# A change to a kernel

A Trainium2 kernel in raw Bass. Each change is traced through the code before it is run; then its result is given, and at the end why.

## The inputs

From the reference program:

~~~python
kernel_name = 'mk_decoder_postln_d2_seqx_r8_db8e00'
~~~

The reference program's inputs, by name, type and shape:

~~~text
x: float32 [8, 256, 128]
ctx_1024: float32 [8, 256, 128]
mask_Bx1xSxS2_if1: int32 [8, 1, 256, 256]
L0_attn_Wq: float32 [128, 128]
L0_attn_Wk: float32 [128, 128]
L0_attn_Wv: float32 [128, 128]
L0_attn_Wo: float32 [128, 128]
L0_ffn_w_router: float32 [128]
L0_ffn_W_qkv: float32 [384, 128]
L0_ffn_W_out: float32 [128, 128]
L0_ffn_g1: float32 [128]
L0_ffn_g2: float32 [128]
L0_ffn_W1: float32 [341, 128]
L0_ffn_W2: float32 [341, 128]
L0_ffn_W3: float32 [128, 341]
L1_attn_wq: float32 [128, 128]
L1_attn_bq: float32 [128]
L1_attn_wk: float32 [128, 128]
L1_attn_bk: float32 [128]
L1_attn_wv: float32 [128, 128]
L1_attn_bv: float32 [128]
L1_attn_wo: float32 [128, 128]
L1_attn_bo: float32 [128]
L1_attn_wfq: float32 [128, 128]
L1_attn_bfq: float32 [128]
L1_attn_wfg: float32 [128, 128]
L1_attn_bfg: float32 [128]
L1_attn_up: float32 [16, 1, 8]
L1_attn_uz: float32 [16, 1, 8]
L1_xattn_Wv: float32 [128, 128]
L1_xattn_Wk: float32 [128, 128]
L1_xattn_Wq: float32 [128, 128]
L1_xattn_Wo: float32 [128, 128]
L1_xattn_bo: float32 [128]
L1_ffn_router_w: float32 [8, 128]
L1_ffn_router_b: float32 [8]
L1_ffn_gate_w: float32 [8, 512, 128]
L1_ffn_up_w: float32 [8, 512, 128]
L1_ffn_down_w: float32 [8, 128, 512]
~~~

## The kernel

This version passes the check below. Parts that the changes do not touch are left out, as marked.

~~~python
from contextlib import ExitStack
import numpy as np
import concourse.bass as bass
from concourse import mybir
F32 = mybir.dt.float32
BF16 = mybir.dt.bfloat16
I32 = mybir.dt.int32
U32 = mybir.dt.uint32
ALU = mybir.AluOpType
ACT = mybir.ActivationFunctionType
AX_X = mybir.AxisListType.X
P = 128
# ... lines 13 to 16 left out
S = 256
T = B * S
NT = T // P
CH = 512
TC = CH // P
NC = T // CH
SCALE = float(DH) ** -0.5
EPS = 1e-5
PARTS = 6
# ... lines 26 to 31 stand in the diff
NPARTS = 4
SEL = 64
F0 = 341
EX = 8
FE = 512
class Batch:
    def __init__(self, c, i=None):
# ... lines 39 to 44 left out
        self.sem, self.base = sem, base
    def at(self, n):
        return self.sem, self.base + n
# ... lines 48 to 60 left out
class Split:
    def __init__(self, g, name, jobs, values, nchunks):
        self.g, self.jobs, self.values, self.nchunks = g, jobs, values, nchunks
        self.has_pe = [j for j in jobs if j["kind"] != "sbuf"]
        kinds = [j["kind"] for j in jobs]
        n, n_v, n_rope = len(jobs), nchunks if values else 0, kinds.count("rope")
        self.projected = g.shared_sem("split_projected", len(self.has_pe))
        self.turned = g.shared_sem("split_turned", n_rope)
        self.rotated = g.shared_sem("split_rotated", n_rope)
# ... lines 70 to 75 left out
        self.kept = g.shared_sem("split_kept", kinds.count("keep"))
        self.written = [g.shared_sem(f"split_written{i}", 48 * len(jobs[i::NPARTS])) for i in range(NPARTS)]
        for n, j in enumerate(self.has_pe):
            j["n_pe"] = n
        for n, j in enumerate(j for j in jobs if j["kind"] == "keep"):
            j["n_keep"] = n
        self.nbuf = 2 if n_rope else 4
    def bank(self, job):
        return 4 // self.nbuf * (job["n_pe"] % self.nbuf)
    def turn(self, n, i):
        return self.g.CX[:, (n % 2 * 2 + i) * TC:(n % 2 * 2 + i + 1) * TC, :].rearrange("p n d -> p (n d)")
    def tensor(self, pe, ready):
        g, nc = self.g, self.g.nc
        per = len(self.jobs) // self.nchunks
        for c in range(self.nchunks):
            ready(c)
            for j in self.jobs[c * per:(c + 1) * per]:
                if j["kind"] == "sbuf":
                    continue
                n, b = j["n_pe"], self.bank(j)
                if n >= self.nbuf:
                    before = self.has_pe[n - self.nbuf]
                    if before["kind"] == "rope":
                        pe.wait_ge(*self.turned.at(before["n_pe"] + 1))
                    elif before["kind"] == "keep":
                        pe.wait_ge(*self.kept.at(before["n_keep"] + 1))
                    else:
                        pe.wait_ge(*self.r1_ready.at(self.jobs.index(before) + 1))
                for i, w in enumerate(j["w"]):
                    last = nc.tensor.matmul(g.bank[b + i][:, :], w, j["src"], start=True, stop=True)
                last.then_inc(self.projected.sem, 1)
            if self.values:
                w, src, bias = self.values
                if c >= 1:
                    pe.wait_ge(*self.v_ready.at(c))
                if bias is not None:
                    nc.tensor.matmul(g.bank[4][:, :].rearrange("p (t d) -> p t d", t=TC), g.ones_row[0:1, :],
                                     bias.unsqueeze(1).to_broadcast([1, TC, D]), start=True, stop=False)
                for t in range(TC):
                    last = nc.tensor.matmul(g.bank[4][:, t * P:(t + 1) * P], src[:, (c * TC + t) * P:(c * TC + t + 1) * P],
                                            w, start=bias is None, stop=bias is None or t == TC - 1)
                last.then_inc(self.v_projected.sem, 1)
    def scalar(self, act, ready=None):
        g, nc = self.g, self.g.nc
        per = len(self.jobs) // self.nchunks
        def first_part(n):
            j = self.jobs[n]
# ... lines 123 to 127 left out
            src = j.get("src")
            if j["kind"] == "rope":
                act.wait_ge(*self.rotated.at(j["n_pe"] + 1))
                src = g.fbuf[n % 2][:, :]
            elif j["kind"] == "psum":
                act.wait_ge(*self.projected.at(j["n_pe"] + 1))
                src = g.bank[self.bank(j)][:, :]
            elif j["kind"] == "keep":
                act.wait_ge(*self.projected.at(j["n_pe"] + 1))
                nc.scalar.activation(j["keep"], g.bank[self.bank(j)][:, :], ACT.Identity,
                                     bias=j["bias"]).then_inc(self.kept.sem, 1)
                act.wait_ge(*self.kept.at(j["n_keep"] + 1))
                src = j["keep"]
            if j["kind"] == "psum" and j.get("bias") is not None:
                nc.scalar.activation(s1, src, ACT.Identity, bias=j["bias"]).then_inc(self.s1_ready.sem, 1)
            else:
                nc.scalar.copy(s1, src).then_inc(self.s1_ready.sem, 1)
# ... lines 145 to 147 left out
        for n in range(len(self.jobs) + 1):
            if n < len(self.jobs):
                first_part(n)
            if n >= 1:
                second_part(n - 1)
            if self.values and n % per == 0 and n >= per:
                c = n // per - 1
                act.wait_ge(*self.v_projected.at(c + 1))
                nc.scalar.copy(g.V[:, c * TC:(c + 1) * TC, :], g.bank[4][:, :].rearrange("p (t d) -> p t d", t=TC))\
# ... lines 157 to 179 stand in the diff
            s1 = g.parts[n % NPARTS][:, 0, :]
            if j["kind"] == "psum" and j.get("bias") is not None:
                ins = nc.vector.scalar_tensor_tensor(g.rbuf[n % 2][:, :], src, j["bias"], s1, ALU.add, ALU.subtract)
# ... lines 183 to 188 stand in the diff
            if n < len(self.jobs) and self.jobs[n]["kind"] == "rope":
                pool.wait_ge(*self.turned.at(self.jobs[n]["n_pe"] + 1))
                if n >= 2:
                    pool.wait_ge(*self.r1_ready.at(n - 1))
                nc.gpsimd.tensor_tensor(g.fbuf[n % 2][:, :], self.turn(n, 0), self.turn(n, 1), ALU.add)\
                  .then_inc(self.rotated.sem, 1)
# ... lines 195 to 199 left out
    def sync(self, sp, first_loads):
        g = self.g
        per = len(self.jobs) // self.nchunks
        for n, j in enumerate(self.jobs):
            c = n // per
            s = g.parts[n % NPARTS]
            rows = j["to"].rearrange("(r d) h t -> (d h) r t", d=DH)[:, :, c * CH:(c + 1) * CH]
            sp.wait_ge(*self.s3_ready.at(n + 1))
            first = 0
            for k in (3, 2, 1):
                part = s[:, 3 - k, :].unsqueeze(1).to_broadcast([P, k, CH]) if j["query"] else s[:, 0:k, :]
# ... lines 211 to 213 left out
            if n == min(NPARTS, len(self.jobs)) - 1:
# ... lines 215 to 217 left out
    def wait_written(self, eng):
        for i in range(NPARTS):
            uses = len(self.jobs[i::NPARTS])
            if uses:
                eng.wait_ge(*self.written[i].at(48 * uses))
class Core:
# ... lines 224 to 263 left out
    def bias_for(self, b, transposed):
        g = self.g
        if self.bias == "batch":
            if transposed:
                return g.mask_k[:, bass.ts(b.no, 2 * S)]
            return g.mask_q[:, bass.ts(b.no, 2 * S)]
        return self.bias[1 if transposed else 0]
    def tensor(self, pe, ready):
# ... lines 272 to 274 left out
        def scores(b, u):
# ... lines 276 to 279 left out
            for hh in range(2):
# ... lines 281 to 285 left out
                for kt in range(nqt):
                    lo, n = self.queries[kt]
                    last = nc.tensor.matmul(bank[:, self.offset[kt]:self.offset[kt] + n],
                                            g.K6[b.par][:, h, kt * P:(kt + 1) * P], g.Q6[b.par][:, h, lo:lo + n],
                                            start=self.bias is None, stop=self.bias is None or kt == nqt - 1)
            last.then_inc(self.st_ready.sem, 1)
        def maxima(b, pair, qt, v):
# ... lines 293 to 298 left out
            if self.bias is not None:
                bias = self.bias_for(b, False)[:, qt * nqt * P:qt * nqt * P + kw]
                nc.tensor.matmul(bank, g.ident_bf[:, :], bias.unsqueeze(1).to_broadcast([P, 2, kw]), start=True, stop=False)
            for a in range(2):
                h = 2 * pair + a
                last = nc.tensor.matmul(bank[:, a, :], g.Q6[b.par][0:MROW, h, qt * P:(qt + 1) * P],
                                        g.K6[b.par][0:MROW, h, 0:kw], start=self.bias is None,
# ... lines 306 to 406 left out
    def vector(self, dve):
# ... lines 408 to 410 left out
        def parts_of_m(b, half):
# ... lines 412 to 416 left out
            t.done(nc.vector.tensor_scalar(hi, m, -1.0, None, ALU.mult))
            nc.vector.scalar_tensor_tensor(lo, m, -1.0, hi, ALU.mult, ALU.subtract).then_inc(self.mb_ready.sem, 1)
        def context(b, qt):
# ... lines 420 to 422 left out
            nc.vector.tensor_tensor(g.CX[:, bass.ds(b.no * nqt + qt, 1), :].rearrange("p o (d h) -> p (o h) d", d=DH),
                                    sums[:, :, 0:DH],
                                    g.rsum[:, :].unsqueeze(2).to_broadcast([P, H, DH]), ALU.mult)\
# ... lines 426 to 466 left out
    def load(self, sp, b, half, rows, which="qkx"):
        g = self.g
        hs, w = slice(8 * half, 8 * half + 8), self.nqt * P
        to = {"q": g.Q6[b.par][0:ROWS, hs, 0:w], "k": g.K6[b.par][0:ROWS, hs, 0:w],
              "x": g.Q6[b.par][XROW:XROW + self.xrows, hs, 0:w]}
        for n, src in zip("qkx", rows):
            if n in which:
                sp.dma_start(to[n], src[:, hs, bass.ts(b.no, w)]).then_inc(self.feat[b.par][half].sem, 16)
    def first_loads(self, sp, rows, which="qkx"):
# ... lines 476 to 478 left out
    def sync(self, sp, rows):
        g = self.g
        w = self.nqt * P
        def m_rows(b, half):
            sp.wait_ge(*self.mts_done.at(b.no * 2 + half + 1))
            for part in range(2):
                sp.dma_start(g.Q6[b.par][MROW + part:MROW + part + 1, 8 * half:8 * half + 8, 0:w],
# ... lines 486 to 498 left out
def rsqrt(g, t, out, v, scratch, n):
    nc = g.nc
    out, v, sq = out[:, 0:n], v[:, 0:n], scratch[:, 0:n]
    t.done(nc.vector.tensor_scalar(out.bitcast(I32), v.bitcast(I32), -0.5, float(0x5F3759DF), ALU.mult, ALU.add))
    for _ in range(3):
        t.done(nc.vector.scalar_tensor_tensor(sq, out, -0.5, out, ALU.mult, ALU.mult))
        t.done(nc.vector.tensor_tensor(sq, sq, v, ALU.mult))
        t.done(nc.vector.scalar_tensor_tensor(out, sq, 1.5, out, ALU.add, ALU.mult))
# ... lines 507 to 510 left out
        last = nc.vector.bn_stats(g.stats[:, i, :], tiles[i])
    t.done(last)
    for i in range(n):
        last = nc.vector.bn_aggr(g.meanvar[:, i, :], g.stats[:, i, :])
# ... lines 515 to 517 left out
def layernorm(g, t, y, out):
    moments(g, t, [y[:, i, :] for i in range(y.shape[1])], g.rstd)
    for i in range(y.shape[1]):
        last = g.nc.vector.tensor_scalar(out[:, i, :], y[:, i, :], g.meanvar[:, i, 0:1], g.rstd[:, i:i + 1],
                                         ALU.subtract, ALU.mult)
    return last
MOMENTS_CHAIN = 3 + 10
class Post:
# ... lines 526 to 529 left out
    def __init__(self, g, name, core, w=None, bias=None, scatter=None, add=None):
        self.g, self.w, self.bias, self.core, self.scatter = g, w, bias, core, scatter
# ... lines 532 to 537 left out
        self.turned = g.shared_sem("post_turned", n)
        self.ct_ready = g.shared_sem("post_ct_ready", n)
        self.projected = g.shared_sem("post_projected", n)
# ... lines 541 to 547 left out
        self.Y = [y[:, :].rearrange("p (t d) -> p t d", t=TC) for y in (*g.turn, *g.fbuf)]
    def run(self, kind, eng, place):
        if place != "after":
            place = (place[0] - self.core.nb, place[1])
        pieces = {"T": self.turn, "C": self.copy, "P": self.project, "A": self.add,
                  "M": self.take_moments, "N": self.norm, "R": self.turn_x,
                  "Q": self.copy_x, "S": self.scatter}
        for piece in self.places.get(place, "").split():
            if piece[0] in self.WHERE[kind] and not (piece[0] in "TCP" and self.w is None):
                pieces[piece[0]](eng, int(piece[1]))
    def turn(self, pe, c):
        g, nc = self.g, self.g.nc
        pe.wait_ge(*self.core.cx_done.at((c + 1) * TC))
        if c == 0:
            pe.wait_ge(*self.core.mx_done.at(NT * H // 2))
        else:
            pe.wait_ge(*self.ct_ready.at(c))
        for t in range(TC):
            last = nc.tensor.transpose(g.bank[4][:, t * P:(t + 1) * P], g.CX[:, c * TC + t, :], g.ident[:, :])
        last.then_inc(self.turned.sem, 1)
    def copy(self, act, c):
        g, nc = self.g, self.g.nc
        act.wait_ge(*self.turned.at(c + 1))
        if c >= 2:
            act.wait_ge(*self.projected.at(c - 1))
        nc.scalar.copy(g.CXT[:, c % 2, :], g.bank[4][:, :]).then_inc(self.ct_ready.sem, 1)
    def project(self, pe, c):
# ... lines 575 to 578 left out
        if self.bias is not None:
            nc.tensor.matmul(g.bank[5][:, :].rearrange("p (t d) -> p t d", t=TC), g.ones_row[0:1, :],
                             self.bias.unsqueeze(1).to_broadcast([1, TC, D]), start=True, stop=False)
# ... lines 582 to 584 left out
        last.then_inc(self.projected.sem, 1)
    def add(self, dve, c):
        g, nc = self.g, self.g.nc
        if self.w is not None:
            dve.wait_ge(*self.projected.at(c + 1))
# ... lines 590 to 594 left out
    def take_moments(self, dve, k):
# ... lines 596 to 599 left out
        nc.vector.scalar_tensor_tensor(g.offset[k][:, :], g.meanvar[:, :, 0], -1.0, g.scale[k][:, :], ALU.mult, ALU.mult)\
# ... lines 601 to 619 left out
    def copy_x(self, act, c):
        g, nc = self.g, self.g.nc
        act.wait_ge(*self.xt_turned.at(c + 1))
        nc.scalar.copy(g.XT[:, c * CH:(c + 1) * CH], g.bank[7][:, :]).then_inc(self.xt_ready.sem, 1)
class Depths:
    NP = B // 2
    FC = [(0, P), (P, P), (2 * P, F0 - 2 * P)]
    def __init__(self, g, name):
# ... lines 628 to 657 left out
        free = [buf[:, :, :].rearrange("p a b -> p (a b)") for buf in g.PT]
# ... lines 659 to 664 left out
        self.HT = sb("HT", [P, CH])
# ... lines 666 to 668 left out
    def select_tensor(self, pe, ready):
        g, nc = self.g, self.g.nc
        for c in range(NC):
            ready(c)
            nc.tensor.matmul(g.bank[c][:, :], g.router[:, :], g.XT[:, c * CH:(c + 1) * CH], start=True, stop=True)\
# ... lines 674 to 703 left out
    def rms(self, t, x, out):
        g, nc = self.g, self.g.nc
        for p in range(self.NP):
            last = nc.vector.scalar_tensor_tensor(self.junk2[:, p, :], x[:, p, :], 1.0, x[:, p, :], ALU.mult, ALU.mult,
                                                  accum_out=self.ss[:, p:p + 1])
        t.done(last)
        t.done(nc.vector.tensor_scalar(g.var[:, 0:self.NP], self.ss[:, :], 1.0 / D, 1e-6, ALU.mult, ALU.add))
        rsqrt(g, t, g.rstd, g.var, g.square, self.NP)
        for p in range(self.NP):
            last = nc.vector.tensor_scalar(out[:, p, :], x[:, p, :], g.rstd[:, p:p + 1], None, ALU.mult)
        return last
    def select_vector(self, dve):
# ... lines 716 to 720 left out
        junk = lambda n: halves[n // 8][:, n % 8 * S:(n % 8 + 1) * S]
        row = lambda n: g.bank[n // TC][:, n % TC // 2 * S:(n % TC // 2 + 1) * S]
        for c in range(NC):
            dve.wait_ge(*self.scored.at(c + 1))
            for n in range(c * TC, (c + 1) * TC):
                last = nc.vector.scalar_tensor_tensor(junk_own[:, n, :], row(n)[:, n % 2 * P:(n % 2 + 1) * P], 1.0,
                                                      g.ident[:, :], ALU.mult, ALU.mult, accum_out=self.scol[:, n:n + 1])
# ... lines 728 to 732 left out
        for n in range(NT):
            last = nc.vector.scalar_tensor_tensor(junk(n), row(n), self.scol[:, n:n + 1], g.earlier[:, n % 2, :],
                                                  ALU.is_equal, ALU.mult, accum_out=self.ties[:, n:n + 1])
        t.done(last)
        t.done(nc.vector.tensor_tensor(self.rank[:, :], self.above[:, :], self.ties[:, :], ALU.add))
        rank = self.rank[:, :].rearrange("p (b k) -> p k b", k=2).unsqueeze(3)
        for k in range(2):
            last = nc.vector.tensor_tensor(self.G[:, k, :, :], g.iota[:, 0:SEL].unsqueeze(1).to_broadcast([P, B, SEL]),
                                           rank[:, k, :, :].to_broadcast([P, B, SEL]), ALU.is_equal)
# ... lines 742 to 806 left out
    def feed_vector(self, dve):
# ... lines 808 to 814 left out
        for n, (lo, w) in enumerate(self.FC):
# ... lines 816 to 818 left out
            nc.vector.scalar_tensor_tensor(self.U[0:w, n, :], self.TH[0:w, n, :], 0.5, g.bank[2 * n + 1][0:w, :],
                                           ALU.mult, ALU.mult).then_inc(self.mixed.sem, 1)
# ... lines 821 to 823 left out
class Gauss:
    def __init__(self, g, name):
# ... lines 826 to 834 left out
        self.turned = g.sem(f"{name}_turned")
# ... lines 836 to 853 left out
    def tensor(self, pe):
# ... lines 855 to 857 left out
        for c in range(NC):
            if c >= 1:
                pe.wait_ge(*self.c_ready.at(c))
            nc.tensor.matmul(g.bank[6][:, :], g.w("a1_fq"), self.MQ[:, c * CH:(c + 1) * CH], start=True, stop=True)\
# ... lines 862 to 869 left out
        for n in range(NT):
# ... lines 871 to 873 left out
            if n % 8 == 7:
                last.then_inc(self.turned.sem, 1)
    def scalar(self, act):
        g, nc = self.g, self.g.nc
        for c in range(NC):
# ... lines 879 to 882 left out
            for k in range(2):
                b = 2 * c + k
                last = nc.scalar.activation(self.C[:, c % 2, k * S:(k + 1) * S], g.bank[6][:, k * S:(k + 1) * S], ACT.Tanh,
# ... lines 886 to 891 left out
        for n in range(2):
            act.wait_ge(*self.turned.at(n + 1))
            nc.scalar.copy(self.AR[:, n * 8 * P:(n + 1) * 8 * P], g.bank[5 + n].bitcast(BF16)[0:6 * H, :])\
              .then_inc(self.copied.sem, 1)
    def vector(self, dve, kept):
# ... lines 897 to 899 left out
        nc.vector.reduce_sum(self.glo[:, :], self.MQ[:, :].rearrange("p (b s) -> p b s", s=S), axis=AX_X)\
          .then_inc(self.summed.sem, 1)
        dve.wait_ge(*self.global_.at(1))
        t.done(nc.vector.tensor_scalar(self.cbias[:, :], g.bank[5][:, 0:B], 1.0 / S, g.col("a1_bfq"), ALU.mult, ALU.add))
# ... lines 904 to 907 left out
        t.done(nc.vector.scalar_tensor_tensor(a, self.ez[:, :, :], -2.0 / (S * S * SCALE), self.ez[:, :, :],
                                              ALU.mult, ALU.mult))
        t.done(nc.vector.scalar_tensor_tensor(b, a, -float(S), self.tp[:, :, :], ALU.mult, ALU.mult))
        for part in range(3):
            src = ab if part == 0 else self.rem
            for m in range(2):
                last = nc.vector.tensor_copy(self.XR[:, :, 3 * m + part, :], src[:, m, :, :])
# ... lines 915 to 918 left out
            for m in range(2):
                last = nc.vector.tensor_tensor(self.rem[:, m, :, :], src[:, m, :, :], self.XR[:, :, 3 * m + part, :],
# ... lines 921 to 927 left out
class Mask:
    def __init__(self, g):
        self.g = g
        self.loaded, self.made, self.turned, self.copied = (g.sem(f"mask_{w}") for w in ("loaded", "made", "turned", "copied"))
    def sync(self, sp):
        g = self.g
        for i in range(2):
            sp.dma_start(g.PT[i][:, :, :].rearrange("p a b -> p (a b)").bitcast(I32).rearrange("p (n k) -> p n k", k=S),
                         g.io["mask"].rearrange("(n p) k -> p n k", p=P)[:, 8 * i:8 * i + 8, :]).then_inc(self.loaded.sem, 16)
    def vector(self, dve):
        g, nc = self.g, self.g.nc
        dve.wait_ge(*self.loaded.at(32))
        for i in range(2):
            nc.vector.tensor_scalar(g.mask_q[:, i * 8 * S:(i + 1) * 8 * S],
                                    g.PT[i][:, :, :].rearrange("p a b -> p (a b)").bitcast(I32), 0.0, NEG_MASK,
                                    ALU.is_equal, ALU.mult).then_inc(self.made.sem, 1)
    def tensor(self, pe):
        g, nc = self.g, self.g.nc
        for i in range(4):
            pe.wait_ge(*self.made.at(i // 2 + 1))
            bank = g.bank[4 + i].bitcast(BF16)
            for n in range(8):
                b, kt, qt = 2 * i + n // 4, n // 2 % 2, n % 2
                last = nc.tensor.transpose(bank[:, n * P:(n + 1) * P],
                                           g.mask_q[:, b * 2 * S + qt * S + kt * P:b * 2 * S + qt * S + kt * P + P],
                                           g.ident_bf[:, :])
            last.then_inc(self.turned.sem, 1)
    def scalar(self, act):
        g, nc = self.g, self.g.nc
        for i in range(4):
            act.wait_ge(*self.turned.at(i + 1))
            nc.scalar.copy(g.mask_k[:, i * 4 * S:(i + 1) * 4 * S], g.bank[4 + i].bitcast(BF16)).then_inc(self.copied.sem, 1)
class Router:
# ... lines 961 to 977 left out
        bank = g.bank[0][:, 0:NT * EX].rearrange("p (n e) -> p n e", e=EX)
# ... lines 979 to 987 left out
    def vector(self, dve):
        g, nc = self.g, self.g.nc
        t = Tally(dve, self.chain)
        wide = lambda ap: ap.unsqueeze(2).to_broadcast([P, NT, EX])
        rows = lambda ap: ap.unsqueeze(1).to_broadcast([P, NT, EX])
        L, W1, W2 = self.L[:, :, :], self.W1[:, :, :], self.W2[:, :, :]
        dve.wait_ge(*self.logits.at(1))
        bank = g.bank[0][:, 0:NT * EX].rearrange("p (n e) -> p n e", e=EX)
        t.done(nc.vector.tensor_tensor(L, bank, rows(g.router_b[:, :]), ALU.add))
        for m, out in ((self.m1, self.first), (self.m2, self.second)):
            t.done(nc.vector.reduce_max(m[:, :], L, axis=AX_X))
            t.done(nc.vector.tensor_tensor(W1, L, wide(m[:, :]), ALU.is_equal))
            t.done(nc.vector.tensor_tensor(W1, W1, rows(g.descending[:, :]), ALU.mult))
            t.done(nc.vector.reduce_max(self.d[:, :], W1, axis=AX_X))
            t.done(nc.vector.tensor_tensor(out[:, :, :], W1, wide(self.d[:, :]), ALU.is_equal))
            if m is self.m1:
                t.done(nc.vector.tensor_scalar(W2, self.first[:, :, :], -1e30, None, ALU.mult))
# ... lines 1005 to 1009 left out
        nc.vector.tensor_tensor(self.gate[:, 1, :], self.d[:, :], self.gate[:, 0, :], ALU.mult)\
          .then_inc(self.routed.sem, 1)
class Experts:
    BLOCKS = 2 * T // P + EX
    FT = FE // P
    def __init__(self, g, router, xs, ys):
# ... lines 1016 to 1020 left out
        self.table = g.sem("experts_table")
# ... lines 1022 to 1025 left out
        self.turned = g.sem("experts_turned")
# ... lines 1027 to 1041 left out
        self.both = sb("experts_both", [P, NT, EX], BF16)
# ... lines 1043 to 1047 left out
        self.before = sb("experts_before", [P, EX, EX])
# ... lines 1049 to 1067 left out
    def place_tensor(self, pe):
        g, nc = self.g, self.g.nc
        both = self.both
        pe.wait_ge(*self.chosen.at(1))
        bank = g.bank[1][:, 0:NT * EX].rearrange("p (n e) -> p n e", e=EX)
        nc.tensor.matmul(bank, g.upper_bf[:, :], both[:, :, :], start=True, stop=False)
        for n in range(NT - 1):
            nc.tensor.matmul(bank[:, n + 1:NT, :], g.ones_bf[:, :],
                             both[:, n:n + 1, :].to_broadcast([P, NT - 1 - n, EX]), start=False, stop=n == NT - 2)
# ... lines 1077 to 1079 left out
    def place_vector(self, dve):
# ... lines 1081 to 1087 left out
        bank = g.bank[1][:, 0:NT * EX].rearrange("p (n e) -> p n e", e=EX)
        n_full = T // P
        t.done(nc.vector.tensor_tensor(self.full[:, :, :], g.bank[2][:, 0:EX].unsqueeze(2).to_broadcast([P, EX, n_full]),
                                       g.multiples[:, :].unsqueeze(1).to_broadcast([P, EX, n_full]), ALU.is_gt))
        t.done(nc.vector.reduce_sum(self.nblocks[:, :], self.full[:, :, :], axis=AX_X))
        t.done(nc.vector.tensor_tensor(self.before[:, :, :], self.nblocks[:, :].unsqueeze(1).to_broadcast([P, EX, EX]),
                                       g.up_to[:, :, :], ALU.mult))
        t.done(nc.vector.reduce_sum(self.until[:, :], self.before[:, :, :], axis=AX_X))
        t.done(nc.vector.tensor_tensor(self.shift[:, :], self.until[:, :], self.nblocks[:, :], ALU.subtract))
        t.done(nc.vector.tensor_scalar(self.shift[:, :], self.shift[:, :], float(P), None, ALU.mult))
        t.done(nc.vector.tensor_tensor(self.place[:, :, :], bank, self.shift[:, :].unsqueeze(1).to_broadcast([P, NT, EX]),
                                       ALU.add))
        for k, work in enumerate((r.W1, r.W2)):
            last = nc.vector.tensor_tensor(work[:, :, :], self.place[:, :, :], chosen[k][:, :, :], ALU.mult)
        t.done(last)
        for k, work in enumerate((r.W1, r.W2)):
# ... lines 1104 to 1106 left out
        t.done(nc.vector.tensor_tensor(self.passed[:, :, :], self.until[0:1, :].unsqueeze(1).to_broadcast([1, self.BLOCKS, EX]),
                                       g.iota[0:1, 0:self.BLOCKS].unsqueeze(2).to_broadcast([1, self.BLOCKS, EX]), ALU.is_le))
        t.done(nc.vector.reduce_sum(self.lookup[:, :], self.passed[:, :, :], axis=AX_X))
        t.done(nc.vector.tensor_scalar(self.lookup[:, :], self.lookup[:, :], float(EX - 1), None, ALU.min))
        nc.vector.tensor_copy(self.lookup_int[:, :], self.lookup[:, :]).then_inc(self.table.sem, 1)
# ... lines 1112 to 1139 left out
    def sync(self, sp, out):
# ... lines 1141 to 1147 left out
        def step(j, i):
            if self.block(j + 2, i) and (i is not None or j + 2 < self.BLOCKS):
                sp.wait_ge(*self.turned.at(Batch(j, i).no + 1))
# ... lines 1151 to 1162 left out
    def tensor(self, pe):
        g, nc = self.g, self.g.nc
        def turn_x(b):
# ... lines 1166 to 1168 left out
            nc.tensor.transpose(g.bank[7][:, 0:P], self.xb[b.par], g.ident[:, :]).then_inc(self.turned.sem, 1)
# ... lines 1170 to 1216 left out
        pe.wait_ge(*self.table.at(1))
# ... lines 1218 to 1222 left out
    def scalar(self, act):
        g, nc = self.g, self.g.nc
        def copy_x(b):
            act.wait_ge(*self.turned.at(b.no + 1))
# ... lines 1227 to 1229 left out
        def step(j, i):
            b, before, after = self.block(j, i), self.block(j - 1, i), self.block(j + 1, i)
            if b:
# ... lines 1233 to 1235 left out
                nc.scalar.activation(g.fbuf[b.par][:, :], g.bank[b.par], ACT.Tanh, scale=0.5).then_inc(self.tanh.sem, 1)
# ... lines 1237 to 1246 left out
    def vector(self, dve):
        g, nc, r, t = self.g, self.g.nc, self.router, self.t
        def step(j, i):
            b, before = self.block(j, i), self.block(j - 1, i)
            if b:
# ... lines 1252 to 1254 left out
                nc.vector.scalar_tensor_tensor(g.turn[b.par][:, :], g.fbuf[b.par][:, :], 1.0, g.bank[b.par],
                                               ALU.add, ALU.mult).then_inc(self.halved.sem, 1)
            if b:
# ... lines 1258 to 1261 left out
                nc.vector.scalar_tensor_tensor(self.hid[b.par][:, :], g.turn[b.par][:, :], 0.5, g.bank[2 + b.par],
                                               ALU.mult, ALU.mult).then_inc(self.mixed.sem, 1)
# ... lines 1264 to 1269 left out
        for c in range(NC):
            dve.wait_ge(*self.gathered[c].at(16 * 2 * TC))
            x = g.X[:, c * TC:(c + 1) * TC, :]
            for k, y in enumerate((g.V, g.CX)):
                for n in range(c * TC, (c + 1) * TC):
                    last = nc.vector.scalar_tensor_tensor(g.X[:, n, :], y[:, n, :], r.gate[:, k, n:n + 1], g.X[:, n, :],
                                                          ALU.mult, ALU.add)
                t.done(last)
            layernorm(g, t, x, x).then_inc(self.normed.sem, 1)
    def gather(self, pool):
# ... lines 1280 to 1282 left out
        for n in range(NT):
            for k, y in enumerate((g.V, g.CX)):
# ... lines 1285 to 1292 left out
class Globals:
# ... lines 1294 to 1296 left out
    def sem(self, name):
        return Signal(self.ctx.enter_context(self.nc.semaphore(name)), 0)
# ... lines 1299 to 1301 left out
        sem, base = self.shared[name]
# ... lines 1303 to 1306 left out
    def allocate(self):
# ... lines 1308 to 1315 left out
        self.CXT = sb("CXT", [P, 2, CH])
        self.BIG = sb("BIG", [P, 3 * EX * FE])
        big = [self.BIG[:, i * H * S // 2:(i + 1) * H * S // 2] for i in range(6)]
        self.Q6 = [b.bitcast(BF16).rearrange("p (h s) -> p h s", h=H) for b in big[0:2]]
        self.K6 = [b.bitcast(BF16).rearrange("p (h s) -> p h s", h=H) for b in big[2:4]]
        self.PT = [b.rearrange("p (h q) -> p h q", h=4) for b in big[4:6]]
        self.VA = [sb(f"VA_{i}", [P, 2, H, PVW]) for i in range(2)]
        self.OT = [sb(f"OT_{i}", [P, 4, S]) for i in range(2)]
        self.MS = sb("MS", [P, 2, H])
        self.MB = [sb(f"MB_{i}", [P, 2, 16], BF16) for i in range(2)]
        self.MT = [sb(f"MT_{i}", [16, S], BF16) for i in range(2)]
        self.rsum = sb("rsum", [P, H])
        self.fbuf = [sb(f"fbuf{i}", [P, CH]) for i in range(2)]
        self.rbuf = [sb(f"rbuf{i}", [P, CH]) for i in range(2)]
        self.turn = [sb(f"turn{i}", [P, CH]) for i in range(2)]
        self.parts = [sb(f"parts{i}", [P, 3, CH], BF16) for i in range(NPARTS)]
# ... lines 1332 to 1341 left out
        self.cos = sb("cos", [P, S])
        self.sin = sb("sin", [P, S])
# ... lines 1344 to 1347 left out
        self.causal_q = sb("causal_q", [P, 2 * S], BF16)
        self.causal_k = sb("causal_k", [P, 2 * S], BF16)
        PS = self.ctx.enter_context(nc.psum_tensor("PS", [P, 8, CH], F32))
        self.bank = [PS[:, i, :] for i in range(8)]
        self.bank2 = [PS[:, 2 * i:2 * i + 2, :] for i in range(2)]
        self.aux_bf = PS[:, 7, :].bitcast(BF16)
        self.mask_q = sb("mask_q", [P, B * 2 * S], BF16)
        self.mask_k = sb("mask_k", [P, B * 2 * S], BF16)
# ... lines 1356 to 1358 left out
        self.earlier = sb("earlier", [P, 2, S])
# ... lines 1360 to 1377 left out
def program(nc, io, out):
    with ExitStack() as ctx:
        g = Globals(nc, ctx, io)
        g.allocate()
        sem = g.sem
        dram = lambda name, shape, dt: nc.dram_tensor(name, shape, dt, kind="Internal").ap()
        rows_q = [dram(f"rows_q{i}", (ROWS, H, T), BF16) for i in range(2)]
        rows_k = [dram(f"rows_k{i}", (ROWS, H, T), BF16) for i in range(2)]
        rows_x = dram("rows_x", (9, H, T), BF16)
        mask = Mask(g)
# ... lines 1388 to 1394 stand in the diff
        xt, ctxt = chunks(g.XT[:, :]), chunks(g.CTXT[:, :])
        jobs = []
        for c in range(NC):
            for wa, wb, to in (("a0_qa", "a0_qb", rows_q[0]), ("a0_ka", "a0_kb", rows_k[0])):
                jobs.append(dict(kind="rope", w=[g.w(wa), g.w(wb)], src=xt[c], to=to, query=to is rows_q[0]))
        split_a0 = Split(g, "sa0", jobs, (g.w("a0_v"), g.XT, None), NC)
        core_a0 = Core(g, "ca0", B, 2)
        post_a0 = Post(g, "pa0", core_a0, g.w("a0_o"))
        jobs = []
        for c in range(NC):
            jobs.append(dict(kind="sbuf", src=xt[c], to=rows_q[1], query=True))
            jobs.append(dict(kind="sbuf", src=ctxt[c], to=rows_k[1], query=False))
        split_x0 = Split(g, "sx0", jobs, None, NC)
# ... lines 1408 to 1410 left out
        jobs = [dict(kind="psum", w=[g.w("f0_q")], src=depths.HT[:, :], to=rows_q[0], query=True),
                dict(kind="psum", w=[g.w("f0_k")], src=depths.HT[:, :], to=rows_k[0], query=False)]
        split_f0 = Split(g, "sf0", jobs, (g.w("f0_v"), depths.HT, None), 1)
        core_f0 = Core(g, "cf0", depths.NP, 1, bias=(g.depth_q[:, :], g.depth_k[:, :]))
        gauss = Gauss(g, "ga1")
        jobs = []
        for c in range(NC):
            jobs.append(dict(kind="keep", w=[g.w("a1_q")], src=xt[c], bias=g.col("a1_bq"),
                             keep=gauss.MQ[:, c * CH:(c + 1) * CH], to=rows_q[1], query=True))
            jobs.append(dict(kind="psum", w=[g.w("a1_k")], src=xt[c], bias=g.col("a1_bk"), to=rows_k[1], query=False))
        split_a1 = Split(g, "sa1", jobs, (g.w("a1_v"), g.XT, g.row("a1_bv")), NC)
        core_a1 = Core(g, "ca1", B, 2, xrows=9)
        post_a1 = Post(g, "pa1", core_a1, g.w("a1_o"), g.row("a1_bo"))
        jobs = []
        for c in range(NC):
            jobs.append(dict(kind="psum", w=[g.w("x1_q")], src=xt[c], to=rows_q[0], query=True))
            jobs.append(dict(kind="psum", w=[g.w("x1_k")], src=ctxt[c], to=rows_k[0], query=False))
        split_x1 = Split(g, "sx1", jobs, (g.w("x1_v"), g.CTXT, None), NC)
# ... lines 1429 to 1433 left out
        def const_rows_in(sp, n):
            for i in range(2):
                sp.dma_start(g.K6[i][XROW:XROW + 16, :, :], io["k_extra"][n % 3]).then_inc(const_rows[n].sem, 16)
# ... lines 1437 to 1439 left out
        def _(sp):
            n_a0 = WEIGHTS.index("a0_o")
            sp.dma_start(g.W[:, 0:n_a0, :], io["weights"][:, 0:n_a0, :]).then_inc(first_in.sem, 16)
            for c in range(NC):
                sp.dma_start(g.XT[:, c * CH:(c + 1) * CH], io["xt"][:, c * CH:(c + 1) * CH]).then_inc(xt_in[c].sem, 16)
                if c == 0:
                    sp.dma_start(g.cos[:, :], io["cos"]).then_inc(first_in.sem, 16)
                    sp.dma_start(g.sin[:, :], io["sin"]).then_inc(first_in.sem, 16)
# ... lines 1448 to 1453 left out
                             (g.multiples, "multiples"), (g.upper_bf, "upper_bf"),
                             (g.ones_bf, "ones_bf")):
                sp.dma_start(ap[:, :], io[name]).then_inc(weights_in.sem, 16)
            for ap, name in ((g.rowvecs, "rowvecs"), (g.up_to, "up_to"), (g.earlier, "earlier"), (g.f0_w12, "f0_w12"), (g.f0_w3, "f0_w3")):
                sp.dma_start(ap[:, :, :], io[name]).then_inc(weights_in.sem, 16)
            sp.dma_start(g.X[:, :, :], io["x"].rearrange("(t p) d -> p t d", p=P)).then_inc(x_in.sem, 16)
# ... lines 1460 to 1466 stand in the diff
            core_a0.sync(sp, (rows_q[0], rows_k[0]))
            def first_loads():
                sp.wait_ge(*core_a0.st_ready.at(8 * B))
                const_rows_in(sp, 1)
                core_x0.first_loads(sp, (rows_q[1], rows_k[1]))
            split_x0.sync(sp, first_loads)
# ... lines 1473 to 1502 left out
        def _(pe):
            pe.wait_ge(*first_in.at(48))
            def ready(c):
                pe.wait_ge(*xt_in[c].at(16))
            split_a0.tensor(pe, ready)
            pe.wait_ge(*weights_in.at(16 * 23))
            pe.wait_ge(*split_a0.v_ready.at(NC))
# ... lines 1510 to 1518 stand in the diff
                pe.wait_ge(*core_a0.ot_done.at(4 * B))
                pe.wait_ge(*core_a0.mx_done.at(16 * B))
            ready()
            post_a0.run("tensor", pe, "after")
            split_x0.tensor(pe, lambda c: None)
            def ready():
# ... lines 1525 to 1604 left out
            post_a1.run("scalar", act, "after")
            split_x1.scalar(act)
            core_x1.scalar(act)
            post_x1.run("scalar", act, "after")
            router.scalar(act)
            experts.scalar(act)
        @block.vector
# ... lines 1612 to 1627 stand in the diff
            last.then_inc(va_zeroed.sem, 1)
            mask.vector(dve)
            dve.wait_ge(*x_in.at(16))
            core_a0.vector(dve)
            post_a0.run("vector", dve, "after")
            split_x0.vector(dve)
            core_x0.vector(dve)
# ... lines 1635 to 1644 left out
            split_x1.vector(dve)
            core_x1.vector(dve)
            post_x1.run("vector", dve, "after")
            router.vector(dve)
            experts.place_vector(dve)
            experts.vector(dve)
        @block.gpsimd
        def _(pool):
            for buf in g.Q6:
                nc.gpsimd.memset(buf[:, :, :].bitcast(F32), 0.0).then_inc(zeroed.sem, 1)
            split_a0.gpsimd(pool)
            def ready():
                pool.wait_ge(*va_zeroed.at(2))
                pool.wait_ge(*split_a0.v_ready.at(NC))
            core_a0.gpsimd(pool, g.V, ready)
            pool.wait_ge(*ctx_in.at(32))
            experts.fill(pool, (0, 1))
            split_x0.gpsimd(pool)
            def ready():
                pool.wait_ge(*ctx_in.at(32))
# ... lines 1665 to 1692 left out
def constants():
    bf = mybir.dt.np(BF16)
    out = {}
    inv_freq = (np.float32(1.0) / np.float32(10000.0) ** (np.arange(0, DH, 2, dtype=np.float32) / np.float32(DH))).astype(np.float32)
    ang = (np.arange(S, dtype=np.float32)[None, :] * inv_freq[DFIRST % (DH // 2)][:, None]).astype(np.float32)
    sign = np.where(DFIRST % DH < DH // 2, -1.0, 1.0).astype(np.float32)[:, None]
    out["cos"] = np.cos(ang).astype(np.float32)
    out["sin"] = (np.sin(ang) * sign).astype(np.float32)
    out["ident"] = np.eye(P, dtype=np.float32)
    out["ident_bf"] = np.eye(P, dtype=np.float32).astype(bf)
    out["ones_row"] = np.ones((1, P), np.float32)
    q, k = np.arange(P)[:, None], np.arange(P)[None, :]
    cq = np.zeros((P, 2 * S), np.float32)
    cq[:, 0:P] = np.where(k > q, NEG_CAUSAL, 0.0)
    cq[:, 2 * P + P:4 * P] = cq[:, 0:P]
    ck = np.zeros((P, 2 * S), np.float32)
# ... lines 1709 to 1713 left out
    tok = np.arange(S)
    out["earlier"] = (tok[None, None, :] < (q + P * np.arange(2)[None, :])[:, :, None]).astype(np.float32)
    out["descending"] = np.broadcast_to(np.arange(EX, 0, -1, dtype=np.float32)[None], (P, EX)).copy()
    out["multiples"] = np.broadcast_to(P * np.arange(T // P, dtype=np.float32)[None], (P, T // P)).copy()
    out["up_to"] = np.broadcast_to(np.tril(np.ones((EX, EX), np.float32))[None], (P, EX, EX)).copy()
    out["upper_bf"] = np.triu(np.ones((P, P), np.float32), 1).astype(bf)
    out["ones_bf"] = np.ones((P, P), np.float32).astype(bf)
    out["iota"] = np.broadcast_to(np.arange(P, dtype=np.float32)[None], (P, P)).copy()
    def three(a):
        a = a.astype(np.float32)
        p1 = a.astype(bf)
        p2 = (a - p1.astype(np.float32)).astype(bf)
        p3 = (a - p1.astype(np.float32) - p2.astype(np.float32)).astype(bf)
        return [p1, p2, p3]
    kx = np.zeros((4, 16, H, S), bf)
    key = np.arange(S, dtype=np.float32)
    kx[1, 0:3] = key.astype(bf)
    j = key - S // 2
    sq1 = (j * j).astype(bf)
    sq2 = (j * j - sq1.astype(np.float32)).astype(bf)
    kx[2, 0:3], kx[2, 3:6], kx[2, 6:9] = sq1, sq2, j.astype(bf)
    out["k_extra"] = kx
    slopes = np.cumprod(np.full((H,), 2.0 ** (-8.0 / H), np.float32)).astype(np.float32)
    qx = np.zeros((16, H, S), bf)
    for n, part in enumerate(three(slopes * np.float32(DH ** 0.5))):
# ... lines 1739 to 1741 left out
def layout(a):
# ... lines 1743 to 1763 left out
    w3 = np.zeros((3 * P, D), np.float32)
    w3[0:F0] = a["L0_ffn_W3"].T[:, DFIRST]
    io["f0_w3"] = w3.reshape(3, P, D).transpose(1, 0, 2)
    upz = np.zeros((D, 2 * H), np.float32)
    for n, name in enumerate(("L1_attn_up", "L1_attn_uz")):
# ... lines 1769 to 1775 left out
    io["mask"] = a["mask_Bx1xSxS2_if1"].reshape(B * S, S)
# ... lines 1777 to 1781 left out
def kernel(**inputs):
# ... lines 1783 to 1787 left out
    io = {n: nc.dram_tensor(f"in_{n}", v.shape, mybir.dt.from_np(v.dtype), kind="ExternalInput").ap()
          for n, v in arrays.items()}
    out = nc.dram_tensor("out_0", (T, D), F32, kind="ExternalOutput").ap()
    program(nc, io, out)
    r = _run(nc, [{f"in_{n}": v for n, v in arrays.items()}], core_ids=[0])
    return r.results[0]["out_0"][:, np.argsort(DFIRST)].reshape(B, S, D)
~~~

## The check

Each version is built for the chip and then run in the instruction-level simulator with its race detector on. The run must end, and the outputs must be finite and agree with the reference within bounds. A version can fail by a data race, a semaphore race, a deadlock, NaN or inf, wrong values, a read of memory that it has not written, or a refusal by the build. The simulator fills memory that was never written with NaN and refuses most reads of bytes that still belong to an earlier tile.

## Change 1, to the kernel above

~~~diff
--- before.py
+++ after.py
@@ -26,6 +26,7 @@
 ROWS = PARTS * DH
 XROW = ROWS
 MROW = 96
+TWO_ONES = float(np.array([0x3F803F80], np.uint32).view(np.float32)[0])
 NEG_CAUSAL = -1e30
 NEG_MASK = -1e20
 PVW = 32
@@ -157,23 +158,23 @@
                    .then_inc(self.v_ready.sem, 1)
     def vector(self, dve):
         g, nc = self.g, self.g.nc
-        for n, j in enumerate(self.jobs):
-            if j["kind"] == "rope":
-                dve.wait_ge(*self.projected.at(j["n_pe"] + 1))
-                if j["n_pe"] >= 2:
-                    dve.wait_ge(*self.rotated.at(j["n_pe"] - 1))
-                b = self.bank(j)
-                for i, table in enumerate((g.cos, g.sin)):
-                    last = nc.vector.tensor_tensor(
-                        self.turn(n, i).rearrange("p (b s) -> p b s", s=S),
-                        g.bank[b + i][:, :].rearrange("p (b s) -> p b s", s=S),
-                        table[:, :].unsqueeze(1).to_broadcast([P, CH // S, S]), ALU.mult)
-                last.then_inc(self.turned.sem, 1)
-                src = g.fbuf[n % 2][:, :]
-            elif j["kind"] == "psum":
+        def rotate(n):
+            j = self.jobs[n]
+            dve.wait_ge(*self.projected.at(j["n_pe"] + 1))
+            if j["n_pe"] >= 2:
+                dve.wait_ge(*self.rotated.at(j["n_pe"] - 1))
+            b = self.bank(j)
+            for i, table in enumerate((g.cos, g.sin)):
+                last = nc.vector.tensor_tensor(
+                    self.turn(n, i).rearrange("p (b s) -> p b s", s=S),
+                    g.bank[b + i][:, :].rearrange("p (b s) -> p b s", s=S),
+                    table[:, :].unsqueeze(1).to_broadcast([P, CH // S, S]), ALU.mult)
+            last.then_inc(self.turned.sem, 1)
+        def remainder(n):
+            j = self.jobs[n]
+            src = {"rope": g.fbuf[n % 2][:, :], "keep": j.get("keep"), "sbuf": j.get("src")}.get(j["kind"])
+            if j["kind"] == "psum":
                 src = g.bank[self.bank(j)][:, :]
-            else:
-                src = j["keep"] if j["kind"] == "keep" else j["src"]
             dve.wait_ge(*self.s1_ready.at(n + 1))
             if n >= 2:
                 dve.wait_ge(*self.s3_ready.at(n - 1))
@@ -183,6 +184,11 @@
             else:
                 ins = nc.vector.tensor_tensor(g.rbuf[n % 2][:, :], src, s1, ALU.subtract)
             ins.then_inc(self.r1_ready.sem, 1)
+        for n in range(len(self.jobs) + 1):
+            if n < len(self.jobs) and self.jobs[n]["kind"] == "rope":
+                rotate(n)
+            if n >= 1:
+                remainder(n - 1)
     def gpsimd(self, pool):
         g, nc = self.g, self.g.nc
         for n in range(len(self.jobs) + 1):
@@ -1388,7 +1394,7 @@
         weights_in = sem("weights_in")
         first_in, x_in, ctx_in = sem("first_in"), sem("x_in"), sem("ctx_in")
         xt_in = [sem(f"xt_in{c}") for c in range(NC)]
-        zeroed, k_zeroed, va_zeroed = sem("zeroed"), sem("k_zeroed"), sem("va_zeroed")
+        zeroed, va_zeroed, ones_set = sem("zeroed"), sem("va_zeroed"), sem("ones_set")
         const_rows = [sem(f"const_rows{i}") for i in range(4)]
         def chunks(ap):
             return [ap[:, c * CH:(c + 1) * CH] for c in range(NC)]
@@ -1460,7 +1466,7 @@
             sp.dma_start(g.CTX[:, :, :], io["ctx"].rearrange("(t p) d -> p t d", p=P)).then_inc(ctx_in.sem, 16)
             sp.dma_start(g.CTXT[:, :], io["ctxt"]).then_inc(ctx_in.sem, 16)
             def first_loads():
-                sp.wait_ge(*zeroed.at(4))
+                sp.wait_ge(*zeroed.at(3))
                 core_a0.first_loads(sp, (rows_q[0], rows_k[0]))
             split_a0.sync(sp, first_loads)
             split_a0.wait_written(sp)
@@ -1510,9 +1516,10 @@
             mask.tensor(pe)
             def ready():
                 pe.wait_ge(*mask.copied.at(4))
+                pe.wait_ge(*ones_set.at(1))
                 pe.wait_ge(*split_a0.r1_ready.at(2 * NC))
                 pe.wait_ge(*split_a0.v_ready.at(NC))
-                pe.wait_ge(*zeroed.at(4))
+                pe.wait_ge(*zeroed.at(3))
             core_a0.tensor(pe, ready)
             def ready():
                 pe.wait_ge(*core_a0.cx_done.at(NT))
@@ -1612,16 +1619,16 @@
         def _(dve):
             for buf in g.K6:
                 last = nc.vector.memset(buf[:, :, :].bitcast(F32), 0.0)
-            last.then_inc(k_zeroed.sem, 1)
-            dve.wait_ge(*k_zeroed.at(1))
-            for buf in g.K6:
-                last = nc.vector.memset(buf[MROW:MROW + 2, :, :], 1.0)
-            last.then_inc(zeroed.sem, 2)
+            last.then_inc(zeroed.sem, 1)
             dve.wait_ge(*first_in.at(48))
             split_a0.vector(dve)
             for buf in g.VA:
                 last = nc.vector.memset(buf[:, :, :, :], 0.0)
             last.then_inc(va_zeroed.sem, 1)
+            dve.wait_ge(*zeroed.at(1))
+            for buf in g.K6:
+                last = nc.vector.memset(buf[MROW:MROW + 2, :, :].bitcast(F32), TWO_ONES)
+            last.then_inc(ones_set.sem, 1)
             dve.wait_ge(*va_zeroed.at(1))
             for buf in g.VA:
                 last = nc.vector.memset(buf[:, :, :, DH:DH + 1], 1.0)
~~~

### Trace

1. The diff, hunk by hunk.
 - `TWO_ONES` is the float whose bits are 0x3F803F80.
 - `Split.vector` is split into `rotate(n)` and `remainder(n)`. They touch the `CX` turn slots, banks 0 to 3, `fbuf`, `rbuf`, and the semaphores `projected`, `rotated`, `turned`, `s1_ready`, `s3_ready`, `r1_ready`.
 - A new loop runs `rotate(n)` before `remainder(n - 1)`.
 - `k_zeroed` goes and `ones_set` comes.
 - The waits of `sp` and `pe` on `zeroed` fall from 4 to 3, and `pe` also waits `ones_set.at(1)`.
 - The DVE block now increments `zeroed` by 1 after zeroing K6. It sets rows 96 and 97 after `split_a0.vector`, behind `dve.wait_ge(*zeroed.at(1))`, as fp32 words.

2. Sizes. `Mask.sync` loads 8 row tiles into each of two PT buffers, so NT = 16, T = 2048, B = 8 and NC = 4. Split a0 has 8 jobs, all rope, so `nbuf` is 2 and each job uses banks 0 and 1 or banks 2 and 3. Values use bank 4.

3. Does the new DVE order deadlock? It runs rotate 0, rotate 1, remainder 0, rotate 2, remainder 1, and so on up to rotate 7, remainder 6, remainder 7.
 - Rotate 2 waits `rotated` >= 1. The Pool add for job 0 needs only `turned` >= 1, which rotate 0 gives.
 - Rotate 2 also needs `projected` >= 3. PE job 2 waits `turned` >= 1 and sits behind the values of chunk 0, which need no `v_ready`.
 - Rotate 4 needs PE past `v_ready.at(1)`. ACT gives that in its iteration n = 2, after `second_part(1)`. That part belongs to job 1, whose remainder precedes rotate 3.
 - Rotate 6 needs `v_ready` >= 2, from ACT iteration 4. That depends on job 3, whose remainder precedes rotate 5.
 - The last trip, n = 8, only runs remainder 7. The order has no cycle in the printed lines.

4. Are the slots still protected? Rotate n writes turn slot n % 2, last read by the Pool add of job n - 2. `rotated.at(n - 1)` covers exactly that add. The Pool add of job n overwrites `fbuf[n % 2]` after `r1_ready.at(n - 1)`, the remainder of job n - 2. That remainder itself waited `s1_ready.at(n - 1)`, so ACT's read is covered too. PE reuses a bank after `turned` of job n - 2, and `turned` sits on the second multiply. The `rbuf` wait is unchanged: `s3_ready.at(n - 1)`. These accesses close.

5. Other job kinds. The dict in `remainder` gives `fbuf`, `keep` or `src`, and `psum` is replaced by the bank. With no rope job the loop is remainder 0, 1, ..., which is the earlier sequence.

6. Is the fp32 ones memset right? Each 32-bit word holds bf16 0x3F80 twice, which is 1.0 and 1.0. The float is about 1.0019, finite and exactly representable. The write goes to SBUF, starts at partition 96, and covers 2 partitions of 2048 words. The access is legal and the values are right.

7. Who reads or writes rows 96 and 97 in between? `first_loads` writes rows `0:ROWS` of K6. With DH = 8 that is 48 rows, and the constant rows go to 48 to 63, both disjoint from 96. The score matmuls read all of K6, behind `pe.wait_ge(*ones_set.at(1))` in `ready`. DVE gives `ones_set` before `mask.vector`, and it needs nothing from the core. Those reads close.

8. The total of `zeroed`. Pool runs `nc.gpsimd.memset(...).then_inc(zeroed.sem, 1)` for two Q6 buffers, giving 2, and DVE adds 1, giving 3. The waits at 3 need every increment, so no subset can meet them, and both are satisfiable.

9. `dve.wait_ge(*zeroed.at(1))` stands where the DVE-only `k_zeroed` wait stood. Which increment meets it? The increment of 1 may come from the Q6[0] memset or the K6 memset. Pool and DVE start these with nothing between them, so either engine's increment can be the one that takes the count to 1. The wait is meant to name the K6 zeroing, but Pool's Q6[0] alone satisfies it, and at Q6[0] the K6 data may still be in flight.

10. Does that leave a data race on K6? The Trainium skill's VectorE page says that the DRAIN between ops is not a fence for data, so a completion is needed. One exists by another path. `turned` is incremented by DVE after the K6 memsets. Pool waits on it and raises `rotated`, and DVE waits `rotated` in rotate 2 and later. If a later DVE completion covers the earlier ones, as each `last.then_inc` here relies on, the K6 zeroing is done before the ones are written. Pool's Q6 increments precede its `rotated` increments in the same way. The bytes should therefore be right, and a K6 data race is unlikely.

11. That chain makes the value 3 by the time the wait is reached, so the wait blocks nothing. It does not change how the semaphore is used: one threshold of 1, two engines incrementing concurrently, and no fixed increment that reaches it. The fault class of a wait that different increments can meet describes this line. Its pass depends on whether the detector excuses a wait whose candidates all precede it. The printed lines do not settle that.

12. Remaining places. The VA memsets keep `va_zeroed` 1 and 2, and `va_zeroed.at(1)` is raised only by DVE. No use of `k_zeroed` remains in the printed lines.

13. Weighing. The DVE reordering, the bit pattern and the moved ones all close; the riskiest data access is the ones memset over zeroed K6, ordered by the `turned` and `rotated` chain. The remaining fault is `dve.wait_ge(*zeroed.at(1))`, which shares its semaphore with Pool's unordered increments. The forecast is a semaphore race there, with a real chance of a pass because the values would be correct.

Verdict before the run: it fails with a semaphore race (chance of passing: 36 in 100).

### Result

The version passed the check.

## Why change 1 passed

A near version failed with a data race:

~~~text
RaceCondition: Serialization hazard (Pool instruction with Q7 core 0 writing SBUF partitions 96-111 then Pool instruction with Q7 core 6 writing SBUF partitions 96-111): the earlier instruction is Pool instruction #8 and engine Pool is only synchronized with Pool instructions through #6 when the current instruction issues; two Q7 cores both reading, or both writing, the same 16 SBUF partitions at the same time can corrupt data and hang the Pool engine (seen on trn2 hardware). Make the Pool engine wait for the earlier instruction's completion before it issues the current one.
Earlier instruction:
[cut]
~~~

From that version to this one (the hunks that bear on the fault; 3 others are left out):

~~~diff
--- before.py
+++ after.py
@@ -1619,5 +1620,5 @@
             for buf in g.K6:
                 last = nc.vector.memset(buf[:, :, :].bitcast(F32), 0.0)
-            last.then_inc(k_zeroed.sem, 1)
+            last.then_inc(zeroed.sem, 1)
             dve.wait_ge(*first_in.at(48))
             split_a0.vector(dve)
@@ -1625,4 +1626,8 @@
                 last = nc.vector.memset(buf[:, :, :, :], 0.0)
             last.then_inc(va_zeroed.sem, 1)
+            dve.wait_ge(*zeroed.at(1))
+            for buf in g.K6:
+                last = nc.vector.memset(buf[MROW:MROW + 2, :, :].bitcast(F32), TWO_ONES)
+            last.then_inc(ones_set.sem, 1)
             dve.wait_ge(*va_zeroed.at(1))
             for buf in g.VA:
@@ -1655,8 +1660,4 @@
             for buf in g.Q6:
                 nc.gpsimd.memset(buf[:, :, :].bitcast(F32), 0.0).then_inc(zeroed.sem, 1)
-            pool.wait_ge(*zeroed.at(2))
-            pool.wait_ge(*k_zeroed.at(1))
-            for buf in g.K6:
-                nc.gpsimd.memset(buf[MROW:MROW + 2, :, :].bitcast(F32), TWO_ONES).then_inc(zeroed.sem, 1)
             split_a0.gpsimd(pool)
             def ready():
~~~

The riskiest place is the new write of the ones. `memset(buf[MROW:MROW + 2, :, :].bitcast(F32), TWO_ONES)` must follow the zeroing of K6, precede the score matmuls, and sit on a suitable engine.

DVE's zeroing is complete before the ones. `turned` is a later DVE completion, Pool waits on it before raising `rotated`, and `rotate(2)` waits on `rotated`. The two Q6 memsets precede Pool's `rotated` increments. So `zeroed` is already 3 when DVE meets `dve.wait_ge(*zeroed.at(1))`. PE reads only after `ones_set.at(1)`.

The near version issued this memset as `nc.gpsimd.memset`. By the message's rule, with cores counted from the operand's start, core 0 writes partitions 96-111 there. A full-height Pool operand gives 96-111 to core 6. The second instruction is likely the first add into `fbuf`. Between the ones memsets and that add Pool waited only on `turned`, which tracks no Pool memset, so Pool was synchronized only through #6 while #8 was open. The GPSIMD page also says consecutive Pool instructions are no barrier between cores.

Here the memset runs on DVE. The Pool instructions printed before the adds are the Q6 memsets over all 128 partitions, so each core keeps its own 16.

On a chip. No chip run of this version is shown, and a pass in the simulator leaves that open.

The trace in hindsight. Step 11 went wrong. It found that the chain "makes the value 3 by the time the wait is reached", yet held that this "does not change how the semaphore is used" and forecast a semaphore race. It assumed that a threshold of 1 with two incrementing engines is a fault in itself. Step 10's own lines, `last.then_inc(self.turned.sem, 1)`, Pool's wait on it and `dve.wait_ge(*self.rotated.at(j["n_pe"] - 1))`, order all three increments before the wait, so no choice among them remains. Step 13 repeats the error when it calls Pool's increments "unordered" and names the wait as the remaining fault.

Step 9 says the K6 data "may still be in flight" at that wait, which step 10 refutes. Step 9 also says the wait stands where the `k_zeroed` wait stood. The old wait came before `split_a0.vector(dve)` and the new one comes after it, and this move is what makes the chain available.

No step asked how Pool's cores map onto a write starting at partition 96, the hazard avoided by keeping the ones on DVE.

To carry over. When a wait's semaphore gains increments from another engine, check whether each increment is already ordered before the wait through other semaphores, or is ordered after the wait or after the increments that the wait counted, before calling it a race. When a memset that starts above partition 0 could go to Pool, count the Q7 cores from its start partition and look for a Pool completion wait or an explicit drain between it and the Pool instructions before and after it on those partitions.
